# A change to a kernel

A Trainium2 kernel in Tile for eight cores. Each change is traced through the code before it is run; then its result is given, and at the end why.

## The inputs

From the reference program:

~~~python
kernel_name = 'mk_seq_postln_d2_jaxref_r8_e1020f'
~~~

The reference program's inputs, by name, type and shape, before any split over the cores:

~~~text
L0_attn_x: bfloat16 [16, 512, 128]
L0_attn_k1: bfloat16 [16, 128]
L0_attn_k2: bfloat16 [16, 128]
L0_attn_k3: bfloat16 [16, 128]
L0_attn_a1: bfloat16 [16, 64, 1]
L0_attn_a2: bfloat16 [16, 64, 1]
L0_attn_b1: bfloat16 [16, 64, 1]
L0_attn_b2: bfloat16 [16, 64, 1]
L0_attn_c: bfloat16 [16, 64, 1]
L0_attn_value_weight: bfloat16 [16, 128, 64]
L0_attn_output_weight: bfloat16 [16, 128, 64]
L0_ffn_Wr: bfloat16 [128, 8]
L0_ffn_br: bfloat16 [8]
L0_ffn_W1: bfloat16 [8, 128, 256]
L0_ffn_b1: bfloat16 [8, 256]
L0_ffn_W2: bfloat16 [8, 256, 128]
L0_ffn_b2: bfloat16 [8, 128]
L1_attn_Wqkv: bfloat16 [384, 128]
L1_attn_Wout: bfloat16 [128, 128]
L1_attn_Wpos: bfloat16 [16, 4]
L1_attn_coeffs: bfloat16 [4, 101]
L1_ffn_gate_w: bfloat16 [8, 128]
L1_ffn_shared_gate: bfloat16 [256, 128]
L1_ffn_shared_up: bfloat16 [256, 128]
L1_ffn_shared_down: bfloat16 [128, 256]
L1_ffn_r_gate: bfloat16 [8, 256, 128]
L1_ffn_r_up: bfloat16 [8, 256, 128]
L1_ffn_r_down: bfloat16 [8, 128, 256]
~~~

## The kernel

This version passes the check below.

~~~python
import numpy as np
import concourse.bass as bass
from concourse import mybir
BF = mybir.dt.bfloat16
FH = mybir.dt.float16
F32 = mybir.dt.float32
ACT = mybir.ActivationFunctionType
OP = mybir.AluOpType
AX = mybir.AxisListType
class Clock:
    def __init__(self):
        self.busy, self.dep, self.done = {}, 0.0, 0.0
    def op(self, eng, cost):
        t = max(self.busy.get(eng, 0.0), self.dep) + cost
        self.busy[eng] = t
        self.done = max(self.done, t + 0.2)
        return t
class Engine:
    def __init__(self, real, name, clock):
        self.real, self.name, self.clock = real, name, clock
    def cost(self, call, aps):
        n = max(int(np.prod(a.shape[1:])) for a in aps)
        if self.name == "T":
            return max(0.023, n * 0.000515)
        if self.name == "S":
            return n / 1400 + 0.15
        if self.name == "G":
            return 0.98 if n < 16 else n * (0.0004 if call == "memset" else 0.00196) + 0.06
        if call == "bn_stats":
            return 0.2
        wide = any(a.dtype == F32 for a in aps)
        rate = 960 if wide else (1920 if call == "tensor_tensor" else 3840)
        return n / rate + 0.065
    def __getattr__(self, call):
        f = getattr(self.real, call)
        def g(*args, **kw):
            aps = [a for a in list(args) + list(kw.values()) if hasattr(a, "shape") and hasattr(a, "dtype")]
            if self.name == "T":
                aps = [kw.get("rhs", aps[0])]
            if call != "dma_start":
                self.clock.op(self.name, self.cost(call, aps))
            return f(*args, **kw)
        return g
def input_shard_spec():
    c8 = ("core_a", "core_b", "hbm")
    return {
        "L0_attn_x": (c8, None, None),
        "L0_attn_a1": (c8, None, None),
        "L0_attn_a2": (c8, None, None),
        "L0_attn_b1": (c8, None, None),
        "L0_attn_b2": (c8, None, None),
        "L0_attn_c": (c8, None, None),
    }
def _pos_matrix():
    proto = np.linspace(0.0, 1.0, 64).astype(np.float32)
    d = np.abs(np.arange(-511, 513))
    d[-1] = 511
    rel = d.astype(np.float32) / np.float32(511)
    idx = np.clip(np.round(rel * np.float32(63)).astype(np.int64), 0, 63)
    m = np.zeros((64, 1024), np.float32)
    for t in range(64):
        k = idx - t
        m[t] = np.where(k >= 0, proto[np.maximum(k, 0)], 0.0)
    return m.astype(np.float16)
def kernel(tc, ins, outs):
    nc = tc.nc
    out = outs[0]
    Q = nc.sync
    clock = Clock()
    V, S, G, T = (Engine(e, n, clock) for e, n in ((nc.vector, "V"), (nc.scalar, "S"), (nc.gpsimd, "G"), (nc.tensor, "T")))
    with (
        tc.manual_schedule(),
        tc.sbuf_pool(name="cst", bufs=1) as cst,
        tc.sbuf_pool(name="wrk", bufs=2) as wrk,
        tc.psum_pool(name="ps", bufs=2) as ps,
        tc.tile_pool(name="dr", bufs=1, space=bass.MemoryType.DRAM) as drp,
    ):
        def const(shape, dt, name):
            return cst.tile(shape, dt, name=name, tag=name)
        def work(shape, dt, name, bufs=2):
            return wrk.tile(shape, dt, name=name, tag=name, bufs=bufs)
        def pw(shape, dt, name):
            return ps.tile(shape, dt, name=name, tag="w", bufs=2)
        def pq(shape, dt, name):
            return ps.tile(shape, dt, name=name, tag="qk", bufs=2)
        def py(shape, dt, name):
            return ps.tile(shape, dt, name=name, tag="y", bufs=1)
        def pv(shape, dt, name):
            return ps.tile(shape, dt, name=name, tag="pv", bufs=1)
        class Stream:
            def __init__(self, name, big, y, gx=(), gh=()):
                self.n, self.big, self.y = name, big, y
                self.gx, self.gh = gx, gh
                self.p = pq if big else pw
            def w(self, shape, dt, name, bufs=1):
                return wrk.tile(shape, dt, name=name, tag=name + self.n, bufs=bufs)
        ident = const([128, 128], BF, "ident")
        iotf = wrk.tile([128, 512], F32, name="iotf", tag="th", bufs=2)
        tri = const([128, 512], BF, "tri")
        identh = const([128, 128], FH, "identh")
        ones1 = const([128, 128], BF, "ones1")
        iw = const([128, 4, 8], F32, "iw")
        pcol = const([128, 1], F32, "pcol")
        mhalf = const([128, 4], F32, "mhalf")
        cblk = const([128, 2], FH, "cblk")
        warm = const([128, 1], F32, "warm")
        b1p = const([128, 256], BF, "b1p")
        b2 = const([128, 128], BF, "b2")
        qz = [const([128, 16, 256], BF, f"qz{i}") for i in range(2)]
        va = [const([128, 4, 16, 9], BF, f"va{i}") for i in range(2)]
        rm = const([128, 4], F32, "rm")
        def consts():
            G.memset(ident[:], 1.0)
            G.affine_select(out=ident[:], in_=ident[:], pattern=[[-1, 128]], compare_op=OP.is_equal, fill=0.0, base=0, channel_multiplier=1)
            G.iota(iotf[:], [[1, 512]], base=0, channel_multiplier=0, allow_small_or_imprecise_dtypes=True)
            G.memset(tri[:], 1.0)
            G.affine_select(out=tri[:], in_=tri[:], pattern=[[1, 512]], compare_op=OP.is_ge, fill=0.0, base=0, channel_multiplier=-1)
            G.iota(iw[:], [[0, 4], [-1, 8]], base=8, channel_multiplier=0, allow_small_or_imprecise_dtypes=True)
            G.iota(pcol[:], [[0, 1]], base=8, channel_multiplier=-1, allow_small_or_imprecise_dtypes=True)
            V.memset(warm[:], 0.0)
            S.activation(warm[:], warm[:], ACT.Sin)
            V.memset(ones1[:], 1.0)
            V.memset(mhalf[:], -0.5)
            V.memset(cblk[:], 0.0)
            V.memset(b1p[:], 0.0)
            V.memset(b2[:], 0.0)
            V.tensor_copy(identh[:], ident[:])
            V.tensor_reduce(rm[:], ident[:, 0:32].rearrange("p (h d) -> p h d", h=4), AX.X, OP.add)
        xin = ins["L0_attn_x"]
        xb = [const([128, 4, 128], BF, f"x{b}") for b in range(2)]
        sraw = const([5, 128], BF, "sraw")
        kraw = const([48, 128], BF, "kraw")
        vw = const([128, 16, 64], BF, "vw")
        owr = wrk.tile([128, 16, 64], BF, name="owr", tag="sl", bufs=2)
        cf = const([4, 64], BF, "cf")
        wpT = const([4, 16], BF, "wpT")
        posm = nc.inline_tensor(_pos_matrix())
        pm = wrk.tile([64, 1024], FH, name="pm", tag="th", bufs=2)
        wr = const([128, 8], BF, "wr")
        br = const([1, 8], BF, "br")
        b1r = b1p[0:8]
        def first_loads():
            for i, n in enumerate(("a1", "b1", "a2", "b2", "c")):
                Q.dma_start(out=sraw[i : i + 1, :], in_=ins["L0_attn_" + n].rearrange("h p o -> o (h p)"))
            Q.dma_start(out=xb[0][:], in_=xin[0].rearrange("(t p) w -> p t w", p=128))
            Q.dma_start(out=vw[:], in_=ins["L0_attn_value_weight"].rearrange("h w a -> w h a"))
            for i in range(3):
                Q.dma_start(out=kraw[16 * i : 16 * i + 16, :], in_=ins[f"L0_attn_k{i + 1}"][:, :])
            Q.dma_start(out=xb[1][:], in_=xin[1].rearrange("(t p) w -> p t w", p=128))
            Q.dma_start(out=owr[:], in_=ins["L0_attn_output_weight"].rearrange("h w a -> w h a"))
        def small_loads():
            G.dma_start(out=cf[:], in_=ins["L1_attn_coeffs"][:, 0:64])
            G.dma_start(out=wpT[:], in_=ins["L1_attn_Wpos"].rearrange("h f -> f h"), allow_slow_non_contiguous=True)
            G.dma_start(out=pm[:], in_=posm[:, :])
            G.dma_start(out=wr[:], in_=ins["L0_ffn_Wr"][:, :])
            G.dma_start(out=br[:], in_=ins["L0_ffn_br"][None, :])
            G.dma_start(out=b1r, in_=ins["L0_ffn_b1"][:, :])
            G.dma_start(out=b2[0:8, :], in_=ins["L0_ffn_b2"][:, :])
        w1 = const([128, 8, 128, 2], BF, "w1")
        w2 = const([128, 8, 2, 128], BF, "w2")
        wqr = const([128, 3, 128], BF, "wqr")
        wor = const([128, 128], BF, "wor")
        gwr = const([8, 128], BF, "gwr")
        graw = const([128, 9, 2, 128], BF, "graw")
        uraw = const([128, 9, 2, 128], BF, "uraw")
        draw = const([128, 9, 128, 2], BF, "draw")
        def load_w():
            Q.dma_start(out=w1[:], in_=ins["L0_ffn_W1"].rearrange("e d (p c) -> d e p c", c=2))
            Q.dma_start(out=w2[:], in_=ins["L0_ffn_W2"].rearrange("e (p c) d -> p e c d", c=2))
            Q.dma_start(out=wqr[:], in_=ins["L1_attn_Wqkv"].rearrange("(k p) d -> p k d", p=128))
            Q.dma_start(out=wor[:], in_=ins["L1_attn_Wout"][:, :])
            Q.dma_start(out=gwr[:], in_=ins["L1_ffn_gate_w"][:, :])
        def load_ffn1():
            Q.dma_start(out=graw[:, 0:8], in_=ins["L1_ffn_r_gate"].rearrange("e (p c) h -> p e c h", c=2))
            Q.dma_start(out=graw[:, 8], in_=ins["L1_ffn_shared_gate"].rearrange("(p c) h -> p c h", c=2))
            Q.dma_start(out=uraw[:, 0:8], in_=ins["L1_ffn_r_up"].rearrange("e (p c) h -> p e c h", c=2))
            Q.dma_start(out=uraw[:, 8], in_=ins["L1_ffn_shared_up"].rearrange("(p c) h -> p c h", c=2))
            Q.dma_start(out=draw[:, 0:8], in_=ins["L1_ffn_r_down"].rearrange("e h (p c) -> h e p c", c=2))
            Q.dma_start(out=draw[:, 8], in_=ins["L1_ffn_shared_down"].rearrange("h (p c) -> h p c", c=2))
        def evac(dst, src, eng):
            if eng is S:
                S.copy(dst, src)
            else:
                eng.tensor_copy(dst, src)
        def transposes(dst, srcs, ncol, eng=(V,), scale=None):
            n = len(srcs)
            for i in range(0, n, 4):
                m = min(4, n - i)
                p = pq([128, 4, ncol], BF, "tps")
                for j in range(m):
                    T.transpose(p[:, j, :], srcs[i + j], ident[0:ncol, 0:ncol])
                yield
                e = eng[(i // 4) % len(eng)]
                if scale is None:
                    evac(dst[:, i : i + m, :], p[:, 0:m, :], e)
                elif e is S:
                    S.activation(dst[:, i : i + m, :], p[:, 0:m, :], ACT.Copy, scale=scale)
                else:
                    e.tensor_scalar(dst[:, i : i + m, :], p[:, 0:m, :], scale, None, OP.mult)
        kT = const([128, 48], BF, "kT")
        owT = const([128, 8, 128], BF, "owT")
        def prep_ow():
            v = wrk.tile([128, 64, 16], BF, name="owp", tag="sl", bufs=2)
            G.tensor_copy(v[:], owr[:].rearrange("w h a -> w a h"))
            return transposes(owT, [v[:, 8 * k : 8 * k + 8, :].rearrange("p a h -> p (a h)") for k in range(8)], 128, (S,))
        eb = const([128, 16, 896], BF, "eb")
        fdr = drp.tile([16, 1024], BF, name="fdr")
        def prep_pos():
            wps = pw([64, 16], F32, "wps")
            T.matmul(wps[:], lhsT=cf[:], rhs=wpT[:], start=True, stop=True)
            wc = const([64, 16], FH, "wc")
            V.tensor_copy(wc[:], wps[:])
            fsb = wrk.tile([16, 1024], BF, name="fsb", tag="hr", bufs=1)
            for i in range(2):
                fps = pw([16, 512], F32, "fps")
                T.matmul(fps[:], lhsT=wc[:], rhs=pm[:, 512 * i : 512 * i + 512], start=True, stop=True)
                S.activation(fsb[:, 512 * i : 512 * i + 512], fps[:], ACT.Exp)
            Q.dma_start(out=fdr[:], in_=fsb[:])
        def load_eb():
            for h in range(16):
                a = fdr[h, 0:1023]
                src = bass.AP(a.tensor, a.offset, [[1, 128], [1, 896]])
                Q.dma_start(out=eb[:, h, :], in_=src)
        wT = const([128, 4, 128], BF, "wT")
        gwT = const([128, 8], BF, "gwT")
        def prep_attn1():
            p = pq([128, 4, 128], BF, "tps")
            for j in range(3):
                T.transpose(p[:, j, :], wqr[:, j, :], ident[:])
            T.transpose(p[:, 3, :], wor[:], ident[:])
            S.copy(wT[:], p[:])
            p2 = pq([128, 8], BF, "gwp")
            T.transpose(p2[:], gwr[:], ident[0:8, 0:8])
            S.copy(gwT[:], p2[:])
            yield
        gT = const([128, 18, 128], BF, "gT")
        uT = const([128, 18, 128], BF, "uT")
        dT = const([128, 18, 128], BF, "dT")
        def prep_ffn1():
            yield from transposes(gT, [graw[:, i // 2, i % 2, :] for i in range(18)], 128, (V, S))
            yield from transposes(uT, [uraw[:, i // 2, i % 2, :] for i in range(18)], 128, (V, S))
            yield from transposes(dT, [draw[:, i // 2, :, i % 2] for i in range(18)], 128, (V, S), scale=0.5)
        def layernorm(c, s, o, nt, eng, mp=None, run_=False):
            st = c.w([128, 4, 6], F32, "st")
            mv = c.w([128, 4, 2], F32, "mv")
            rs = c.w([128, 4], F32, "rs")
            nm = c.w([128, 4], F32, "nm")
            ve = c.w([128, 4], F32, "ve")
            for t in range(nt):
                V.bn_stats(st[:, t, :], s[:, t, :])
                if t % 2:
                    yield
            for t in range(nt):
                V.bn_aggr(mv[:, t, :], st[:, t, :])
            if mp is None:
                V.tensor_scalar(ve[:, 0:nt], mv[:, 0:nt, 1], 1e-5, None, OP.add)
            else:
                V.tensor_tensor(ve[:, 0:nt], mv[:, 0:nt, 1], mp[1][:, 0:nt], OP.mult)
                V.tensor_scalar(ve[:, 0:nt], ve[:, 0:nt], 1e-5, None, OP.add)
            G.tensor_tensor(rs[:, 0:nt], ve[:, 0:nt], mhalf[:, 0:nt], OP.pow)
            yield
            yield
            if mp is not None:
                V.tensor_tensor(rs[:, 0:nt], rs[:, 0:nt], mp[0][:, 0:nt], OP.mult)
            if S in eng:
                V.scalar_tensor_tensor(nm[:, 0:nt], mv[:, 0:nt, 0], -1.0, rs[:, 0:nt], OP.mult, OP.mult)
            for t in range(nt):
                e = eng[t % len(eng)]
                if e is S:
                    S.activation(o[:, t, :], s[:, t, :], ACT.Identity, scale=rs[:, t : t + 1], bias=nm[:, t : t + 1])
                else:
                    e.tensor_scalar(o[:, t, :], s[:, t, :], mv[:, t, 0:1], rs[:, t : t + 1], OP.subtract, OP.mult)
                if t % 2:
                    yield
        def transpose_x(c, dst, src, idn, dt, nt=4, eng=V):
            p = c.p([128, 4, 128], dt, "xtp")
            for t in range(nt):
                T.transpose(p[:, t, :], src[:, t, :], idn[:])
            yield
            evac(dst[:, 0 : 128 * nt].rearrange("p (t n) -> p t n", t=nt), p[:, 0:nt, :], eng)
        def xt_tile(c, name, dt):
            return wrk.tile([128, 512], dt, name=name, tag="xT" + c.n, bufs=2)
        vst = [wrk.tile([128, 4, 64, 16], BF, name=f"vs{b}", tag=("xm", "vs1")[b], bufs=1) for b in range(2)]
        vs = [[vst[b][:, t] for t in range(4)] for b in range(2)]
        x0T = [const([128, 512], BF, f"x0T{b}") for b in range(2)]
        x2T = [const([128, 512], FH, f"x2T{b}") for b in range(2)]
        zs = [const([128, 4, 48], F32, f"zs{b}") for b in range(2)]
        def l0x(c, b):
            xT = x0T[b]
            run(transpose_x(c, xT, xb[b], ident, BF, eng=S if b == 0 else V))
            yield
            z = c.p([128, 4, 48], F32, "z")
            for t in range(4):
                T.matmul(z[:, t, :], lhsT=xT[:, 128 * t : 128 * t + 128], rhs=kT[:], start=True, stop=True)
            V.tensor_copy(zs[b][:, :, 0:16], z[:, :, 0:16])
            V.tensor_scalar(zs[b][:, :, 16:48], z[:, :, 16:48], 20.0, -20.0, OP.min, OP.max)
            V.tensor_tensor(zc[b][:, 1], zs[b][:, :, 16:32], zs[b][:, :, 32:48], OP.subtract)
            yield
        def l0v(c, b, engines):
            xT = x0T[b]
            for t in range(4):
                p = c.p([128, 16, 64], F32, "vp")
                for h in (0, 8):
                    T.matmul(p[:, h : h + 8, :], lhsT=xT[:, 128 * t : 128 * t + 128], rhs=vw[:, h : h + 8, :], start=True, stop=True)
                evac(vs[b][t], p[:].rearrange("p h a -> p a h"), engines[t])
                yield
        zc = [const([128, 2, 4, 16], F32, f"zc{b}") for b in range(2)]
        cr = [const([128, 2, 4, 16], BF, f"cr{b}") for b in range(2)]
        p2c = const([128, 4, 8, 2], F32, "p2c")
        def l0c(b, gv):
            z = zs[b][:, :, 0:16].rearrange("p t (r h) -> p t r h", h=2)
            for t in range(4):
                V.tensor_tensor(zc[b][:, 0, t].rearrange("p (r h) -> p r h", h=2), z[:, t], gv[:, 0, t], OP.add)
            V.tensor_scalar(zc[b][:, 0], zc[b][:, 0], 20.0, -20.0, OP.min, OP.max)
            if b == 0:
                V.tensor_scalar(p2c[:].rearrange("p t r h -> p r t h"), gv[:, 1].rearrange("p t r h -> p r t h"), 20.0, -20.0, OP.min, OP.max)
            V.tensor_tensor(zc[b][:, 1], zc[b][:, 1], p2c[:].rearrange("p t r h -> p t (r h)"), OP.subtract)
            S.activation(cr[b][:], zc[b][:], ACT.Exp)
        class L0b:
            def __init__(self, b, y):
                self.b = b
                tag, n = (("msk", 1), ("pr", 6))[b]
                if b == 0:
                    cva = wrk.tile([128, 4, 64, 16], BF, name="cv", tag=tag, bufs=n)
                    self.cvs = [cva[:, t] for t in range(4)]
                else:
                    self.cvs = [wrk.tile([128, 64, 16], BF, name=f"cv{t}", tag=tag, bufs=n)[:] for t in range(4)]
                self.yf, self.o, self.p = y, {}, {}
            def den(self):
                c = cr[self.b]
                self.dp = pw([128, 4, 16], F32, "den")
                for t in range(4):
                    for u in range(t):
                        T.matmul(self.dp[:, t, :], lhsT=ones1[:], rhs=c[:, 0, u, :], start=(u == 0), stop=False)
                    T.matmul(self.dp[:, t, :], lhsT=tri[:, 0:128], rhs=c[:, 0, t, :], start=(t == 0), stop=False)
                    T.matmul(self.dp[:, t, :], lhsT=ident[:], rhs=c[:, 1, t, :], start=False, stop=True)
            def recip(self):
                rd = work([128, 4, 16], F32, "rd")
                V.reciprocal(rd[:], self.dp[:])
                rh = work([128, 4, 16], BF, "rh")
                V.tensor_copy(rh[:], rd[:])
                rdr = work([128, 2, 4, 8, 16], BF, "rdr", bufs=1)
                V.tensor_copy(rdr[:, 0], rh[:].unsqueeze(2).to_broadcast([128, 4, 8, 16]))
                V.tensor_tensor(rdr[:, 1], rd[:].unsqueeze(2).to_broadcast([128, 4, 8, 16]), rh[:].unsqueeze(2).to_broadcast([128, 4, 8, 16]), OP.subtract)
                rdp = pw([128, 512], F32, "rdp")
                for u in range(4):
                    for j in range(2):
                        T.matmul(rdp[:, 128 * u : 128 * u + 128], lhsT=rdr[:, j, u].rearrange("p a h -> p (a h)"), rhs=ident[:], start=(j == 0), stop=(j == 1))
                self.rden = work([128, 512], F32, "rden")
                S.copy(self.rden[:], rdp[:])
            def cv(self, t):
                V.tensor_tensor(self.cvs[t], vs[self.b][t], cr[self.b][:, 0, t : t + 1, :].to_broadcast([128, 64, 16]), OP.mult)
            def rv(self, t, eng):
                eng.tensor_tensor(vs[self.b][t], vs[self.b][t], cr[self.b][:, 1, t : t + 1, :].to_broadcast([128, 64, 16]), OP.mult)
            def res(self):
                self.y = self.yf([128, 4, 128], F32, "y0")
                for t in range(4):
                    T.matmul(self.y[:, t, :], lhsT=x0T[self.b][:, 128 * t : 128 * t + 128], rhs=ident[:], start=(t == 0), stop=False, skip_group_check=True)
            def cum(self, k, halves=(0, 1)):
                if 0 in halves:
                    self.p[k] = pq([128, 2, 512], F32, "cum")
                p = self.p[k]
                for j in halves:
                    kk = 2 * k + j
                    for t in range(4):
                        T.matmul(p[:, j, 128 * t : 512], lhsT=self.cvs[t][:, 8 * kk : 8 * kk + 8, :], rhs=tri[:, 0 : 512 - 128 * t],
                                 start=(t == 0), stop=False, skip_group_check=True)
                    for t in range(4):
                        T.matmul(p[:, j, 128 * t : 128 * t + 128], lhsT=vs[self.b][t][:, 8 * kk : 8 * kk + 8, :], rhs=ident[:],
                                 start=False, stop=(t == 3), skip_group_check=True)
            def omul(self, k):
                self.o[k] = o = work([128, 2, 512], BF, "o0", bufs=3)
                V.tensor_tensor(o[:], self.p[k][:], self.rden[:].unsqueeze(1).to_broadcast([128, 2, 512]), OP.mult)
            def ymm(self, k):
                for j in range(2):
                    for t in range(4):
                        T.matmul(self.y[:, t, :], lhsT=self.o[k][:, j, 128 * t : 128 * t + 128], rhs=owT[:, 2 * k + j, :],
                                 start=False, stop=(2 * k + j == 7), skip_group_check=True)
        def argmax8(c, l, nt):
            mx = c.w([128, 4], F32, "mx")
            V.tensor_reduce(mx[:, 0:nt], l[:, 0:nt, :], AX.X, OP.max)
            eq = c.w([128, 4, 8], F32, "eq")
            V.tensor_tensor(eq[:, 0:nt], l[:, 0:nt], mx[:, 0:nt].unsqueeze(2).to_broadcast([128, nt, 8]), OP.is_equal)
            V.tensor_tensor(eq[:, 0:nt], eq[:, 0:nt], iw[:, 0:nt], OP.mult)
            m2 = c.w([128, 4], FH, "m2")
            V.tensor_reduce(m2[:, 0:nt], eq[:, 0:nt], AX.X, OP.max)
            return mx, m2
        def bcast_T(c, col, nt, name):
            p = c.p([128, 512], F32, name)
            for t in range(nt):
                T.matmul(p[:, 128 * t : 128 * t + 128], lhsT=col[:, t : t + 1].to_broadcast([128, 128]), rhs=identh[:], start=True, stop=True)
            return p
        def ffn0(c, b, x1, x2, ln, e1):
            xT = xt_tile(c, "x1T", FH)
            yield from transpose_x(c, xT, x1, identh, FH, eng=e1)
            yield
            l = c.p([128, 4, 8], F32, "l0")
            for t in range(4):
                T.matmul(l[:, t, :], lhsT=xT[:, 128 * t : 128 * t + 128], rhs=wr[:], start=True, stop=False)
                T.matmul(l[:, t, :], lhsT=ones1[0:1, :], rhs=br[:], start=False, stop=True)
            yield
            mx, m2 = argmax8(c, l, 4)
            d = c.w([128, 4, 8], F32, "ld")
            V.tensor_tensor(d[:], l[:], mx[:].unsqueeze(2).to_broadcast([128, 4, 8]), OP.subtract)
            S.activation(d[:], d[:], ACT.Exp)
            yield
            ip = bcast_T(c, m2, 4, "idp")
            yield
            idx = work([128, 512], FH, "idx")
            evac(idx[:], ip[:], e1)
            dn = c.w([128, 4], F32, "dn")
            V.tensor_reduce(dn[:], d[:], AX.X, OP.add)
            mp = c.w([128, 4], F32, "mp")
            V.reciprocal(mp[:], dn[:])
            mq = c.w([128, 4], F32, "mq")
            V.tensor_tensor(mq[:], mp[:], mp[:], OP.mult)
            yield
            dg = work([128, 4, 128], FH, "dg", bufs=1)
            m = wrk.tile([128, 8, 512], FH, name="msk", tag="msk", bufs=1)
            xm = wrk.tile([128, 8, 512], FH, name="xm", tag="xm", bufs=1)
            ohT = work([128, 512], BF, "ohT", bufs=1)
            h = work([128, 2, 512], BF, "h0", bufs=1)
            pc = [c.p([128, 512], F32, "hp") for _ in range(2)]
            def hp(e):
                for i in range(2):
                    T.matmul(pc[i][:], lhsT=w1[:, e, :, i], rhs=xm[:, e, :], start=(e == 0), stop=False)
            for e in c.gx:
                V.tensor_scalar(m[:, e, :], idx[:], float(8 - e), None, OP.is_equal)
                G.tensor_tensor(xm[:, e, :], xT[:], m[:, e, :], OP.mult)
            order = [e for e in range(8) if e not in c.gx]
            for n, e in enumerate(order):
                V.tensor_scalar(m[:, e, :], idx[:], float(8 - e), None, OP.is_equal)
                V.tensor_tensor(xm[:, e, :], xT[:], m[:, e, :], OP.mult)
                if n:
                    hp(order[n - 1])
                if n < 4:
                    S.activation(dg[:, n, :], identh[:], ACT.Copy, scale=dn[:, n : n + 1])
                yield 0
            V.tensor_scalar(ohT[:], idx[:], pcol[:], None, OP.is_equal)
            hp(order[-1])
            for g in c.gx:
                hp(g)
            for i in range(2):
                T.matmul(pc[i][:], lhsT=b1p[:].rearrange("k (p c) -> k p c", c=2)[:, :, i], rhs=ohT[:], start=False, stop=True)
            yield
            y = c.y([128, 4, 128], F32, "y1")
            for t in range(4):
                T.matmul(y[:, t, :], lhsT=ohT[:, 128 * t : 128 * t + 128], rhs=b2[:], start=(t == 0), stop=False, skip_group_check=True)
                T.matmul(y[:, t, :], lhsT=dg[:, t, :], rhs=x1[:, t, :], start=False, stop=False, skip_group_check=True)
            for i in range(2):
                if i == 0 and e1 is S:
                    S.activation(h[:, i, :], pc[i][:], ACT.Relu)
                else:
                    V.tensor_scalar(h[:, i, :], pc[i][:], 0.0, None, OP.max)
            yield 0
            yield from select_out(c, y, h, m, lambda e, i: w2[:, e, i, :], 4)
            yield 0
            for _ in layernorm(c, y, x2, 4, ln, (mp, mq)):
                yield 0
            yield
        def select_out(c, y, h, m, w, nt):
            n = 128 * nt
            order = [e for e in range(8) if e not in c.gh] + list(c.gh)
            hms = {}
            def hm_(e):
                hms[e] = work([128, 2, 512], BF, "hmg" if e in c.gh else "hm", bufs=2)
                (G if e in c.gh else V).tensor_tensor(hms[e][:, :, 0:n], h[:, :, 0:n], m[:, e : e + 1, 0:n].to_broadcast([128, 2, n]), OP.mult)
            def ym_(e, last):
                for i in range(2):
                    for t in range(nt):
                        T.matmul(y[:, t, :], lhsT=hms[e][:, i, 128 * t : 128 * t + 128], rhs=w(e, i),
                                 start=False, stop=(last and i == 1), skip_group_check=True)
            for e in c.gh:
                hm_(e)
            for k, e in enumerate(order):
                if e not in c.gh:
                    hm_(e)
                if k:
                    ym_(order[k - 1], False)
                yield 0
            ym_(order[-1], True)
        def qkv(c, b, x2, res, e1):
            xT = x2T[b]
            yield from transpose_x(c, xT, x2, identh, FH, eng=e1)
            yield
            xR = xt_tile(c, "x2R", FH)
            V.tensor_copy(xR[:].rearrange("p (t n) -> p t n", t=4), xT[:].rearrange("p (t n) -> p t n", t=4)[:, :, ::-1])
            qT = work([128, 512], BF, "qT")
            kT_ = work([128, 512], BF, "kT_")
            p = c.p([128, 512], F32, "qp")
            T.matmul(p[:], lhsT=wT[:, 0, :], rhs=xT[:], start=True, stop=True)
            yield
            evac(qT[:], p[:], V)
            if b == 0:
                for h in range(4):
                    V.tensor_scalar(qz[0][:, h, :], qT[:, 0:256], rm[:, h : h + 1], None, OP.mult)
                load_qz(0, qT, 4)
                load_qz(1, qT)
            p = c.p([128, 512], F32, "qp")
            T.matmul(p[:], lhsT=wT[:, 1, :], rhs=xR[:], start=True, stop=True)
            res.extend((qT, kT_, va[b]))
            yield
            evac(kT_[:], p[:], e1)
            p = c.p([128, 4, 128], F32, "vp1")
            for t in range(4):
                T.matmul(p[:, t, :], lhsT=xR[:, 128 * t : 128 * t + 128], rhs=wT[:, 2, :], start=True, stop=True)
            yield
            evac(va[b][:, :, :, 0:8], p[:].rearrange("p t (h d) -> p t h d", h=16), e1)
            res.append(True)
            yield
        def load_qz(qh, qT, h0=0):
            for h in range(h0, 16):
                Q.dma_start(out=qz[qh][8 * h : 8 * h + 8, h, :], in_=qT[8 * h : 8 * h + 8, 256 * qh : 256 * qh + 256])
        SC = float(8.0 ** -0.5)
        ready = set()
        units = [(b, qh, h0, jt) for b in range(2) for qh in range(2) for h0 in (0, 4, 8, 12) for jt in range(4)]
        sc, pr, acc = {}, {}, {}
        r = [[], []]
        def u_scores(n):
            b, qh, h0, jt = units[n]
            sc[n] = pq([128, 4, 256], F32, "sc")
            for i in (0, 2):
                T.matmul(sc[n][:, i : i + 2, :], lhsT=r[b][1][:, 128 * jt : 128 * jt + 128],
                         rhs=qz[qh][:, h0 + i : h0 + i + 2, :], start=True, stop=True)
        def u_exp(n):
            pr[n] = work([128, 4, 256], BF, "pr", bufs=6)
            S.activation(pr[n][:], sc.pop(n)[:], ACT.Exp, scale=SC)
        def on_pool(n):
            return n % 8 in (1, 4, 6)
        def u_bias(n):
            b, qh, h0, jt = units[n]
            off = 384 - 128 * jt + 256 * qh
            (G if on_pool(n) else V).tensor_tensor(pr[n][:], pr[n][:], eb[:, h0 : h0 + 4, off : off + 256], OP.mult)
        def u_values(n):
            b, qh, h0, jt = units[n]
            if n % 16 == 0:
                acc[0] = pv([128, 2, 16, 9], F32, "acc")
            a, p = acc[0], pr.pop(n)
            for i in range(4):
                for it in range(2):
                    T.matmul(a[:, it, h0 + i, :], lhsT=p[:, i, 128 * it : 128 * it + 128], rhs=r[b][2][:, jt, h0 + i, :],
                             start=(n % 16 == 0 and i == 0 and it == 0), stop=(jt == 3), skip_group_check=True)
            if n % 16 == 15:
                rc = work([128, 2, 16], F32, "rc")
                V.reciprocal(rc[:], a[:, :, :, 8])
                V.tensor_tensor(o1[b][:, 2 * qh : 2 * qh + 2, :].rearrange("p t (h d) -> p t h d", h=16), a[:, :, :, 0:8],
                                rc[:].unsqueeze(3).to_broadcast([128, 2, 16, 8]), OP.mult)
                ready.add((b, qh))
        class Attn:
            def __init__(self, before):
                self.before, self.s, self.e, self.m, self.v = before, {}, {}, {}, -1
            def scores(self, n):
                clock.dep = self.e.get(n - 2, 0.0)
                u_scores(n)
                self.s[n] = clock.busy["T"] + 0.2
            def exps(self):
                self.scores(0)
                for n in range(len(units)):
                    while self.v < n - 6:
                        self.vals.step()
                    self.before(n)
                    if n + 1 < len(units):
                        self.scores(n + 1)
                    clock.dep = self.s[n]
                    u_exp(n)
                    self.e[n] = clock.busy["S"] + 0.2
                    yield self.e[n] - 0.9
            def biases(self):
                for n in range(len(units)):
                    while n not in self.e:
                        yield
                    yield self.e[n]
                    u_bias(n)
                    self.m[n] = clock.busy["G" if on_pool(n) else "V"] + 0.2
            def values(self):
                for n in range(len(units)):
                    while n not in self.m:
                        if n in self.e:
                            self.bias.step()
                        yield
                    yield self.m[n]
                    u_values(n)
                    self.v = n
            def chains(self, now):
                self.exp, self.bias, self.vals = (Chain(g, now) for g in (self.exps(), self.biases(), self.values()))
                return [self.exp, self.bias, self.vals]
        class Chain:
            def __init__(self, gen, ready=0.0, late=0.0):
                self.gen, self.ready, self.late, self.live = gen, ready, late, True
            def step(self):
                clock.dep = clock.done = self.ready
                try:
                    at = next(self.gen)
                    self.ready = at or max(clock.done, self.ready + 0.3)
                except StopIteration:
                    self.live = False
        def merge(chains, until=None):
            while any(c.live for c in (chains if until is None else [until])):
                min((c for c in chains if c.live), key=lambda c: c.ready + c.late).step()
        def proj(c, b, o1, x3, t0, nt, eng, e1):
            oT = xt_tile(c, "oT", BF)
            yield from transpose_x(c, oT, o1[:, t0 : t0 + nt], ident, BF, nt, e1)
            yield
            p = c.y([128, 4, 128], F32, "yp")
            for t in range(nt):
                T.matmul(p[:, t, :], lhsT=oT[:, 128 * t : 128 * t + 128], rhs=wT[:, 3, :], start=True, stop=False)
                T.matmul(p[:, t, :], lhsT=x2T[b][:, 128 * (t0 + t) : 128 * (t0 + t) + 128], rhs=identh[:], start=False, stop=True)
            yield
            yield from layernorm(c, p, x3[:, t0 : t0 + nt], nt, eng)
            yield
        def ffn1_tiles():
            return (
                wrk.tile([128, 8, 512], FH, name="msk", tag="msk", bufs=1),
                wrk.tile([128, 8, 512], FH, name="xm", tag="xm", bufs=1),
                work([128, 2, 512], BF, "h0", bufs=1),
                work([128, 2, 512], BF, "hr", bufs=1),
            )
        def ffn1(c, x3, fin, t0, nt, eng, e1, tiles):
            n = 128 * nt
            x3v = x3[:, t0 : t0 + nt]
            xT = xt_tile(c, "x3T", FH)
            yield from transpose_x(c, xT, x3v, identh, FH, nt, e1)
            yield
            l = c.p([128, 4, 8], F32, "l1")
            for t in range(nt):
                T.matmul(l[:, t, :], lhsT=xT[:, 128 * t : 128 * t + 128], rhs=gwT[:], start=True, stop=True)
            yield
            mx, m2 = argmax8(c, l, nt)
            sg = c.w([128, 4], F32, "sg")
            S.activation(sg[:, 0:nt], mx[:, 0:nt], ACT.Tanh, scale=0.5)
            sgh = c.w([128, 4], FH, "sgh")
            V.tensor_scalar(sgh[:, 0:nt], sg[:, 0:nt], 0.5, 0.5, OP.mult, OP.add)
            y = c.y([128, 4, 128], F32, "y2")
            for t in range(nt):
                T.matmul(y[:, t, :], lhsT=xT[:, 128 * t : 128 * t + 128], rhs=identh[:], start=(t == 0), stop=False, skip_group_check=True)
            yield
            ip = bcast_T(c, m2, nt, "idp")
            sp = bcast_T(c, sgh, nt, "scp")
            yield
            idx = work([128, 512], FH, "idx")
            evac(idx[:, 0:n], ip[:, 0:n], e1)
            xsT = xt_tile(c, "xsT", FH)
            V.tensor_tensor(xsT[:, 0:n], xT[:, 0:n], sp[:, 0:n], OP.mult)
            tiles.extend(ffn1_tiles() if not tiles else ())
            m, xm, hs, hr = (i[:, :, 128 * t0 : 128 * t0 + n] for i in tiles)
            yield
            class Glu:
                def __init__(self, ci, h):
                    self.ci, self.h = ci, h
                    self.g = c.p([128, 512], F32, "gp")
                    self.u = c.p([128, 512], F32, "up")
                def mm(self, e, xx, first, last):
                    T.matmul(self.g[:, 0:n], lhsT=gT[:, 2 * e + self.ci, :], rhs=xx, start=first, stop=last)
                    T.matmul(self.u[:, 0:n], lhsT=uT[:, 2 * e + self.ci, :], rhs=xx, start=first, stop=last)
                def act(self):
                    self.th = work([128, 512], F32, "th")
                    S.activation(self.th[:, 0:n], self.g[:, 0:n], ACT.Tanh, scale=0.5)
                def mul(self):
                    sl = work([128, 512], F32, "sl")
                    V.scalar_tensor_tensor(sl[:, 0:n], self.th[:, 0:n], 1.0, self.g[:, 0:n], OP.add, OP.mult)
                    V.tensor_tensor(self.h[:, self.ci, 0:n], sl[:, 0:n], self.u[:, 0:n], OP.mult)
            def mask(e, eng):
                V.tensor_scalar(m[:, e, 0:n], idx[:, 0:n], float(8 - e), None, OP.is_equal)
                eng.tensor_tensor(xm[:, e, 0:n], xsT[:, 0:n], m[:, e, 0:n], OP.mult)
            vm = iter([e for e in range(8) if e not in c.gx])
            def masks(k):
                for _ in range(k):
                    e = next(vm, None)
                    if e is not None:
                        mask(e, V)
            g = Glu(0, hs)
            g.mm(8, xT[:, 0:n], True, True)
            for e in c.gx:
                mask(e, G)
            yield
            g.act()
            masks(2)
            yield
            g.mul()
            yield
            g = Glu(1, hs)
            g.mm(8, xT[:, 0:n], True, True)
            masks(2)
            yield
            g.act()
            masks(2)
            yield
            g.mul()
            yield
            order = [e for e in range(8) if e not in c.gx] + list(c.gx)
            for ci in range(2):
                g = Glu(ci, hr)
                for k, e in enumerate(order):
                    g.mm(e, xm[:, e, 0:n], k == 0, k == 7)
                    if ci == 0:
                        masks(1)
                    if ci == 0 and k in (2, 4):
                        for t in range(nt):
                            T.matmul(y[:, t, :], lhsT=hs[:, k // 4, 128 * t : 128 * t + 128], rhs=dT[:, 16 + k // 4, :],
                                     start=False, stop=False, skip_group_check=True)
                    if k % 2:
                        yield
                g.act()
                yield
                g.mul()
                yield
            yield from select_out(c, y, hr, m, lambda e, i: dT[:, 2 * e + i, :], nt)
            yield
            yield from layernorm(c, y, fin, nt, eng)
            yield
        pending = []
        def send(b, fin, t0, nt):
            ev_ = work([128, 8, 256], BF, "ev", bufs=2)
            with tc.collective(replica_groups=[list(range(8))], shared_outs=[ev_[:]], sems=1) as cc:
                (recv,) = cc.sems
                cc.remote_dma_broadcast_einops(ev_[:], fin[:, 0:nt].rearrange("p t w -> p (t w)"), remote_sem=recv, repeat="R p f -> S p R f")
                cc.wait_inc(recv, 16, acquire=[ev_[:]])
            o = out.rearrange("(r b) (t p) w -> b t p r w", b=2, p=128)[b]
            e = ev_[:].rearrange("p r (t w) -> t p r w", t=nt)
            pending.extend((o[t0 + t], e[t]) for t in range(nt))
        def flush(engines):
            for i, (o, e) in enumerate(pending):
                engines[i % len(engines)].dma_start(out=o, in_=e)
            pending.clear()
        def drive(main, side, k, drain=True):
            for m in main:
                for _ in range(k if m is None else m):
                    next(side, None)
            if drain:
                for _ in side:
                    pass
        def run(g):
            for _ in g:
                pass
        def chain(*gs):
            for g in gs:
                yield from g
        x1 = [const([128, 4, 128], FH, f"x1_{b}") for b in range(2)]
        x2 = [const([128, 4, 128], FH, f"x2_{b}") for b in range(2)]
        x3 = [const([128, 4, 128], FH, f"x3_{b}") for b in range(2)]
        o1 = [const([128, 4, 128], BF, f"o1_{b}") for b in range(2)]
        fin = [const([128, 4, 128], BF, f"fin{i}") for i in range(4)]
        A = Stream("a", True, pv, (4,), (6,))
        B = Stream("b", False, pv)
        C = Stream("b", False, py)
        D = Stream("b", False, py, (4,), (6,))
        F = Stream("a", False, py, (1, 4, 6), (2, 6))
        def tail(c, b, f, t0, nt, eng, e1, tiles):
            while any((b, (t0 + t) // 2) not in ready for t in range(nt)):
                yield
            yield from proj(c, b, o1[b], x3[b], t0, nt, eng, e1)
            yield from ffn1(c, x3[b], fin[f], t0, nt, eng, e1, tiles)
            for t in range(0, nt, 2):
                send(b, fin[f][:, t : t + 2], t0 + t, 2)
        MAGIC = 12582912.0
        TWOPI = 2 * np.pi
        if True:
            first_loads()
            consts()
            abp = pw([128, 5], BF, "abp")
            T.transpose(abp[:], sraw[:], ident[0:5, 0:5])
            abf = const([128, 5], F32, "abf")
            V.tensor_scalar(abf[:, 0:4:2], abp[:, 0:4:2], float(1.0 / (511.0 * TWOPI)), None, OP.mult)
            V.tensor_scalar(abf[:, 1:4:2], abp[:, 1:4:2], float(1.0 / TWOPI), None, OP.mult)
            small_loads()
            lx = l0x(B, 0)
            sinv = []
            for f in range(2):
                sarg = wrk.tile([128, 512], F32, name="sarg", tag="pr", bufs=6)
                skk = wrk.tile([128, 512], F32, name="skk", tag="pr", bufs=6)
                sv = wrk.tile([128, 512], FH, name="sinv", tag="o0", bufs=3)
                V.tensor_scalar(sarg[:], iotf[:], abf[:, 2 * f : 2 * f + 1], abf[:, 2 * f + 1 : 2 * f + 2], OP.mult, OP.add)
                V.tensor_scalar(skk[:], sarg[:], MAGIC, None, OP.add)
                V.scalar_tensor_tensor(skk[:], skk[:], MAGIC, sarg[:], OP.subtract, OP.subtract)
                S.activation(sv[:], skk[:], ACT.Sin, scale=float(-TWOPI))
                sinv.append(sv)
                if f == 0:
                    next(lx)
                    V.tensor_copy(cblk[0:64, 0:1], abp[0:64, 4:5])
                    V.tensor_copy(cblk[64:128, 1:2], abp[64:128, 4:5])
            S.activation(warm[:], warm[:], ACT.Exp)
            run(transposes(kT[:].rearrange("p (o k) -> p o k", o=1), [kraw[:]], 48))
            lx1 = l0x(B, 1)
            lv = l0v(A, 0, [S, V, S, V])
            next(lv)
            pps = pw([128, 4, 2, 2], F32, "pps")
            for f in range(2):
                for t in range(4):
                    T.matmul(pps[:, t, f, :], lhsT=sinv[f][:, t * 128 : t * 128 + 128], rhs=cblk[:], start=True, stop=True)
            mine = const([128, 16], F32, "mine")
            V.tensor_copy(mine[:], pps[:].rearrange("p t f h -> p (t f h)"))
            gat = const([128, 8, 16], F32, "gat")
            with tc.collective(replica_groups=[list(range(8))], shared_outs=[gat[:]], sems=1) as cc:
                (recv,) = cc.sems
                cc.remote_dma_broadcast_einops(gat[:], mine[:], remote_sem=recv, repeat="R p f -> S p R f")
                cc.wait_inc(recv, 16, acquire=[gat[:]])
            gv = gat[:].rearrange("p r (t f h) -> p f t r h", t=4, f=2)
            ow = prep_ow()
            for i in range(2):
                G.memset(va[i][:, :, :, 8:9], 1.0)
            for h in (0, 8):
                G.memset(qz[0][:, h : h + 8], 0.0)
            next(lx)
            next(lx1)
            next(lv)
            next(lx1)
            next(lv)
            l0c(0, gv)
            next(lv)
            l0c(1, gv)
            lv1 = l0v(A, 1, [S, S, S, S])
            b0, b1 = L0b(0, py), L0b(1, pv)
            b0.den()
            b0.cv(0)
            b0.rv(0, G)
            b0.recip()
            b0.cv(1)
            next(lv1)
            next(lv1)
            b0.rv(1, G)
            b0.cv(2)
            b0.cv(3)
            run(ow)
            b0.rv(2, V)
            b0.rv(3, V)
            next(lv1)
            next(lv1)
            b1.den()
            for t in range(2):
                b1.cv(t)
                b1.rv(t, G)
            b0.res()
            b0.cum(0)
            b0.cum(1)
            prep_pos()
            load_w()
            load_ffn1()
            load_eb()
            b0.omul(0)
            b0.ymm(0)
            b1.cv(2)
            b1.rv(2, G)
            b0.cum(2)
            b0.omul(1)
            b1.cv(3)
            b1.rv(3, G)
            b0.ymm(1)
            b1.recip()
            b0.cum(3)
            b0.omul(2)
            b0.ymm(2)
            b1.res()
            b1.cum(0)
            b0.omul(3)
            b0.ymm(3)
            ln0 = layernorm(F, b0.y, x1[0], 4, [S])
        def l0_rest():
            for k in range(1, 4):
                b1.cum(k, (0,))
                yield
                b1.cum(k, (1,))
                yield
                b1.omul(k - 1)
                yield
                b1.ymm(k - 1)
                yield
            b1.omul(3)
            yield
            b1.ymm(3)
            yield
            yield from layernorm(B, b1.y, x1[1], 4, [S])
            yield
        def zero_qz1():
            for h in (0, 8):
                G.memset(qz[1][:, h : h + 8], 0.0)
            yield
        run(prep_attn1())
        now = max(clock.busy.values())
        first = Chain(chain(ln0, zero_qz1(), ffn0(F, 0, x1[0], x2[0], [S], S), qkv(F, 0, x2[0], r[0], V)), now)
        side = Chain(chain(l0_rest(), prep_ffn1()), now, 0.5)
        merge([first, side], first)
        merge([side])
        last, state = [], [0]
        def before(n):
            if n + 1 == 32:
                while len(r[1]) < 4:
                    side.step()
            if n >= 16 and r[1] and not state[0]:
                load_qz(0, r[1][0])
                state[0] = 1
            if n + 1 == 32:
                load_qz(1, r[1][0])
        now = max(clock.busy.values())
        main = Attn(before).chains(now)
        side = Chain(chain(ffn0(C, 1, x1[1], x2[1], [V], V), qkv(C, 1, x2[1], r[1], V), tail(C, 0, 0, 0, 4, [V], V, [])), now, -0.6)
        merge(main + [side], main[2])
        end = Chain(tail(A, 1, 2, 2, 2, [S], S, last), main[2].ready)
        merge([side])
        flush([Q])
        merge([Chain(tail(D, 1, 1, 0, 2, [V], V, last), main[2].ready), end])
        flush([Q, S])
~~~

## The check

Each version is built for the chip and then run in the instruction-level simulator with its race detector on. The run must end, and the outputs must be finite and agree with the reference within bounds. A version can fail by a data race, a semaphore race, a deadlock, NaN or inf, wrong values, a read of memory that it has not written, or a refusal by the build. The simulator fills memory that was never written with NaN and refuses most reads of bytes that still belong to an earlier tile. Tile gives a tile its slot at its first write; tiles of one tag take their slots in the order in which the code first writes them, while other ready work may be reordered; a deadlock over slots is found when the kernel is built.

## Change 1, to the kernel above

~~~diff
--- before.py
+++ after.py
@@ -161,8 +161,8 @@
         wqr = const([128, 3, 128], BF, "wqr")
         wor = const([128, 128], BF, "wor")
         gwr = const([8, 128], BF, "gwr")
-        graw = const([128, 9, 2, 128], BF, "graw")
-        uraw = const([128, 9, 2, 128], BF, "uraw")
+        graw = wrk.tile([128, 9, 2, 128], BF, name="graw", tag="ev", bufs=2)
+        uraw = wrk.tile([128, 9, 2, 128], BF, name="uraw", tag="ev", bufs=2)
         draw = const([128, 9, 128, 2], BF, "draw")
         def load_w():
             Q.dma_start(out=w1[:], in_=ins["L0_ffn_W1"].rearrange("e d (p c) -> d e p c", c=2))
@@ -237,6 +237,8 @@
         uT = const([128, 18, 128], BF, "uT")
         dT = const([128, 18, 128], BF, "dT")
         def prep_ffn1():
+            while "l0" not in ready:
+                yield
             yield from transposes(gT, [graw[:, i // 2, i % 2, :] for i in range(18)], 128, (V, S))
             yield from transposes(uT, [uraw[:, i // 2, i % 2, :] for i in range(18)], 128, (V, S))
             yield from transposes(dT, [draw[:, i // 2, :, i % 2] for i in range(18)], 128, (V, S), scale=0.5)
@@ -415,6 +417,8 @@
             mq = c.w([128, 4], F32, "mq")
             V.tensor_tensor(mq[:], mp[:], mp[:], OP.mult)
             yield
+            while b and ("ffn0", b - 1) not in ready:
+                yield
             dg = work([128, 4, 128], FH, "dg", bufs=1)
             m = wrk.tile([128, 8, 512], FH, name="msk", tag="msk", bufs=1)
             xm = wrk.tile([128, 8, 512], FH, name="xm", tag="xm", bufs=1)
@@ -454,6 +458,7 @@
                     V.tensor_scalar(h[:, i, :], pc[i][:], 0.0, None, OP.max)
             yield 0
             yield from select_out(c, y, h, m, lambda e, i: w2[:, e, i, :], 4)
+            ready.add(("ffn0", b))
             yield 0
             for _ in layernorm(c, y, x2, 4, ln, (mp, mq)):
                 yield 0
@@ -608,12 +613,13 @@
             yield
             yield from layernorm(c, p, x3[:, t0 : t0 + nt], nt, eng)
             yield
-        def ffn1_tiles():
+        def ffn1_tiles(nt):
+            x, n = "" if nt == 4 else "h", 128 * nt
             return (
-                wrk.tile([128, 8, 512], FH, name="msk", tag="msk", bufs=1),
-                wrk.tile([128, 8, 512], FH, name="xm", tag="xm", bufs=1),
-                work([128, 2, 512], BF, "h0", bufs=1),
-                work([128, 2, 512], BF, "hr", bufs=1),
+                wrk.tile([128, 8, n], FH, name="msk" + x, tag="msk" + x, bufs=1),
+                wrk.tile([128, 8, n], FH, name="xm" + x, tag="xm" + x, bufs=1),
+                work([128, 2, n], BF, "h0" + x, bufs=1),
+                work([128, 2, n], BF, "hr" + x, bufs=1),
             )
         def ffn1(c, x3, fin, t0, nt, eng, e1, tiles):
             n = 128 * nt
@@ -641,8 +647,7 @@
             evac(idx[:, 0:n], ip[:, 0:n], e1)
             xsT = xt_tile(c, "xsT", FH)
             V.tensor_tensor(xsT[:, 0:n], xT[:, 0:n], sp[:, 0:n], OP.mult)
-            tiles.extend(ffn1_tiles() if not tiles else ())
-            m, xm, hs, hr = (i[:, :, 128 * t0 : 128 * t0 + n] for i in tiles)
+            m, xm, hs, hr = (i[:, :, 0:n] for i in ffn1_tiles(tiles))
             yield
             class Glu:
                 def __init__(self, ci, h):
@@ -868,6 +873,7 @@
             yield
             b1.ymm(3)
             yield
+            ready.add("l0")
             yield from layernorm(B, b1.y, x1[1], 4, [S])
             yield
         def zero_qz1():
@@ -876,10 +882,11 @@
             yield
         run(prep_attn1())
         now = max(clock.busy.values())
-        first = Chain(chain(ln0, zero_qz1(), ffn0(F, 0, x1[0], x2[0], [S], S), qkv(F, 0, x2[0], r[0], V)), now)
-        side = Chain(chain(l0_rest(), prep_ffn1()), now, 0.5)
-        merge([first, side], first)
-        merge([side])
+        first = Chain(chain(ln0, zero_qz1(), ffn0(F, 0, x1[0], x2[0], [S], S), qkv(A, 0, x2[0], r[0], V)), now)
+        side = Chain(chain(l0_rest(), ffn0(C, 1, x1[1], x2[1], [V], V), qkv(C, 1, x2[1], r[1], V), tail(C, 0, 0, 0, 4, [V], V, 4)), now, 0.4)
+        prep = Chain(prep_ffn1(), now, 1.0)
+        merge([first, side, prep], first)
+        merge([prep])
         last, state = [], [0]
         def before(n):
             if n + 1 == 32:
@@ -892,10 +899,10 @@
                 load_qz(1, r[1][0])
         now = max(clock.busy.values())
         main = Attn(before).chains(now)
-        side = Chain(chain(ffn0(C, 1, x1[1], x2[1], [V], V), qkv(C, 1, x2[1], r[1], V), tail(C, 0, 0, 0, 4, [V], V, [])), now, -0.6)
+        side.late = -0.6
         merge(main + [side], main[2])
-        end = Chain(tail(A, 1, 2, 2, 2, [S], S, last), main[2].ready)
-        merge([side])
+        end = Chain(tail(A, 1, 2, 0, 2, [S], S, 2), main[2].ready)
+        merge([side, end], side)
         flush([Q])
-        merge([Chain(tail(D, 1, 1, 0, 2, [V], V, last), main[2].ready), end])
+        merge([Chain(tail(D, 1, 1, 2, 2, [V], V, 4), main[2].ready), end])
         flush([Q, S])
~~~

### Trace

1. Hunks in order.
   - `graw`, `uraw` leave `cst` for tag "ev" (bufs=2).
   - `prep_ffn1` spins until "l0" is in `ready`.
   - `ffn0` with b=1 spins until `("ffn0", 0)`, which is added after `select_out`.
   - `ffn1_tiles(nt)` makes either full tiles or half tiles under the new tags mskh, xmh, h0h, hrh. `ffn1` slices them 0:n.
   - `l0_rest` adds "l0".
   - The first merge now has three chains. b=0's `qkv` moves to Stream A (tag qk). Stream C's `ffn0` for b=1 joins the side chain.
   - `end` takes t0=0 and D takes t0=2; `end` also steps while side finishes.

2. Space, in bytes per partition.
   - cst without graw and uraw: eb 28672, qz 16384, gT/uT/dT 13824, w1+w2 8192, draw 4608, fin 4096, x1/x2/x3/o1 8192, x0T+x2T 4096, va 2304, xb, vw and owT 2048 each, zs 1536, zc 1024, tri 1024, wT 1024, and small tiles 5376, giving 106496.
   - wrk: th 4096, sl 4096, hr 2048, xm 8192, vs1 8192, msk 8192, pr 12288, o0 6144, rd+rh 768, rdr 2048, rden 4096, xTa/xTb 4096, stream statistics 1408, idx 2048, dg+ohT 2048, h0 2048, hm+hmg 8192, qT+kT_ 4096, rc 256, ev 2×4608=9216, half tiles 4096+4096+1024+1024=10240. Sum 103808.
   - Total 210304. The Trainium skill's SBUF page leaves about 208 KiB, 212992, after the descriptor scratch. It fits with more than 2,500 to spare. PSUM tags are unchanged: w 2 banks, qk 4, y 1, pv 1.

3. "ev" order: graw and uraw are written in `load_ffn1`, and the first `ev_` comes in a tail, after `merge([prep])`. Every transpose that reads graw and uraw is therefore issued before any `send`. `shared_outs=[ev_[:]]` puts the collective's landing zone under the tile's dependencies, and all cores run the same order. How peers learn that the slot is free lies inside the collective and is not printed; slot reuse there is not new, since four sends share two slots.

4. Can F and C fight over tag "w"? Both use `pw`. F holds both slots as `pc` from `hp(order[0])` until the relu into `h`. If C's `xtp` transpose were issued in between, TensorE would wait on a slot freed only by F's later matmuls behind it: a deadlock. The gate in `ffn0` stands after `xtp`, `l0` and `idp`, so it does not prevent this. The Clock model must decide, counted from now=0.

5. F's steps: bn pairs end 0.6 and 1.2; the pow makes it 2.38; then 2.68, 3.65, 4.33. `zero_qz1` costs two memsets of 0.88, so 6.29. Transpose 6.82, evac 7.54, logits 7.92, argmax 8.61, idp 9.08, idx 9.79. The first mask step charges three GpSimd products of 1.06, so ready is 13.18. There the first `hp` is issued and the window opens. The next steps are at about 13.9, 15.6, 16.3 and 17.2. The last issues ten 512-column matmuls, 2.64, so the relu step comes at about 20.1.

6. Side's steps, key = ready + 0.4. Each `cum` half takes 0.92, `omul` 1.13, `ymm` 0.53. Keys run 0.4, 1.5, 2.6, 4.0, 4.7, 5.8, 7.0, 8.3, 9.0, 10.4, 11.5, 12.9, then `omul(3)` 13.6, `ymm(3)` 15.4, and "l0" with the first statistics at 16.2. The layernorm then runs at 17.1, 18.0, 19.2, 19.5 and 20.2; the closing `yield` of `l0_rest` is near 20.9; C's first transpose is near 21.2.

7. So C's first `pw` write follows F's relu by about 1 us of model time. Could prep shift it? Prep starts with "l0" at about 16.2 and adds at most one 0.264 transpose group ahead of F's matmul burst; its S and V evacuations delay side as well. The relu moves to perhaps 20.4. The order stands, although by a narrow margin. After the relu F no longer uses `pw`, because its `qkv` uses A.

8. Single-buffer tags dg, msk, xm, ohT, h0: C passes `while b and ("ffn0", b - 1) not in ready` only after F's `select_out` has issued its last `ym_`, so every older reader precedes C's writes. Tag "y": C's `y1` is first written eight mask steps later, while F's layernorm of the old one needs about seven steps. Even if a little is outstanding, those reads sit on V and S and do not need C's blocked matmul, as long as no evacuation that waits on TensorE work behind it is issued ahead of them.

9. Tag "qk" between prep and A's `qkv`: each writes a tile in one step and evacuates it at the start of its next, before writing another. Each chain thus holds one of two slots over a yield, and its own evacuation, already issued, frees one. Prep waits for "l0", added after the last `omul`, so `cum` tiles are out of the way. No cycle follows with slots from the free pool.

10. Attention: `before` steps side until `len(r[1])` is 4; if `qkv` for b=1 ran early the loop is empty. `load_qz(0, r[1][0])` still waits for n>=16, past the qh=0 scores of b=0. qT has two slots for two tiles. qz[1] is zeroed in the first chain before b=0's `load_qz(1, qT)`.

11. Tail concurrency: C uses pw, py and the "b" tags; `end` uses pq, pv and the "a" tags. Masks differ by suffix: C passes 4, `end` passes 2, and D passes 4 after C finished. Shared hm, bufs=2: chain C holding hm_k and A holding hm_j, a new hm waits for `ym_` of hm_k, which is next on TensorE and does not depend on the waiting VectorE write. It resolves. th is written by act and read one step later, one per chain.

12. Indices: `end` uses fin[2] and reads o1[1][:, 0:2], gated by ready (1,0); D uses fin[1], rows 2:4, gated by (1,1). x3 halves are disjoint and `send(b, ..., t0 + t, 2)` places them accordingly. A slice of 0:256 fits the half tiles. Could `end` send before `flush([Q])`, needing a third ev? Side has run its tail through the second half of attention, so it should finish well ahead of an `end` that starts only at main's close.

13. Names: `ready` is created before any generator runs; "l0" and ("ffn0", b) do not collide with (b, qh). The tag "h0h" is distinct from "h0".

14. Weighing: no certain fault was found. The riskiest new access is C's transpose into tag "w" beside F's two `pc` tiles; the printed costs place it after the relu into `h`, and the layernorm steps following `ready.add("l0")` supply the distance. Slot deadlock is the leading residual risk, then the space margin of about 2,500 bytes. The forecast is a pass.

Verdict before the run: it passes the check (chance of passing: 72 in 100).

### Result

The version passed the check.

## Why change 1 passed

A near version deadlocked:

~~~text
concourse.bass_interp.DeadlockException: Deadlock detected!
Tile tps_636 (needed by I-637, InstMatmult from kernel.py::42) is waiting for a slot of tag 'qk' of pool 'ps' (bufs=2); all of that tag's slots are held by cum_582, cum_625.
If the tiles on a line above must be live at the same time, raise bufs= for their tag or give some of them another tag.
Core 0, ins I-638, InstMatmult from kernel.py::42 deadlocked waiting for instruction I-637, InstMatmult from kernel.py::42 to start in instruction I-638
Core 0, ins I-639, InstMatmult from kernel.py::42 deadlocked waiting for instruction I-638, InstMatmult from kernel.py::42 to start in instruction I-639
~~~

From that version to this one:

~~~diff
--- before.py
+++ after.py
@@ -238,4 +238,6 @@
         dT = const([128, 18, 128], BF, "dT")
         def prep_ffn1():
+            while "l0" not in ready:
+                yield
             yield from transposes(gT, [graw[:, i // 2, i % 2, :] for i in range(18)], 128, (V, S))
             yield from transposes(uT, [uraw[:, i // 2, i % 2, :] for i in range(18)], 128, (V, S))
@@ -416,4 +418,6 @@
             V.tensor_tensor(mq[:], mp[:], mp[:], OP.mult)
             yield
+            while b and ("ffn0", b - 1) not in ready:
+                yield
             dg = work([128, 4, 128], FH, "dg", bufs=1)
             m = wrk.tile([128, 8, 512], FH, name="msk", tag="msk", bufs=1)
@@ -455,4 +459,5 @@
             yield 0
             yield from select_out(c, y, h, m, lambda e, i: w2[:, e, i, :], 4)
+            ready.add(("ffn0", b))
             yield 0
             for _ in layernorm(c, y, x2, 4, ln, (mp, mq)):
@@ -869,4 +874,5 @@
             b1.ymm(3)
             yield
+            ready.add("l0")
             yield from layernorm(B, b1.y, x1[1], 4, [S])
             yield
~~~

The tightest place is tag "qk", two slots. `b1.cum(k, (0,))` takes the second slot while the previous `cum` is still unread, so both stay held until `b1.omul(k - 1)` is issued on VectorE and runs.

The near version let `prep_ffn1` start at once. The message shows `tps_636` waiting while `cum_582` and `cum_625` hold both slots, with later matmuls stuck behind it on TensorE. The message does not name the VectorE side. The printed costs give it: in model time prep's first transposes come after the first `cum` half, prep's key is then about 2.39, and the side chain's `omul` key is about 2.71. The transposes' VectorE evacuation is thus issued ahead of the `omul` that would free a slot.

In this version `while "l0" not in ready: yield` holds prep back, and `ready.add("l0")` stands after `b1.omul(3)` and `b1.ymm(3)`. By then every reader of a `cum` tile has been issued. The base kernel needs no such guard: its `side = Chain(chain(l0_rest(), prep_ffn1()), now, 0.5)` starts prep only after `l0_rest` has ended, so no transpose of prep can come before `b1.omul(3)`.

The rule, from the message and the code: two live tiles fill the tag, and in-order queues must not put a slot's release behind its waiter. Tile finds this at build.

On a chip. No chip run of this version is shown, and a pass in the simulator leaves that open.

The trace in hindsight. The forecast was right. Step 9 decided it: "added after the last `omul`, so `cum` tiles are out of the way". That is the guard the near version lacked.

Step 2 recounts to 106496 + 103808 = 210304 bytes, more than 2,500 spare; step 5 agrees when the chains are interleaved at the printed costs, and so does step 6 up to the layernorm step at 20.2. The last two figures of step 6 are too early: F's relu, issued at about 20.1, first takes ScalarE for 0.52, so the closing `yield` comes near 21.7 and C's first transpose near 22.0. The margin in step 7 is therefore nearer 1.9 us than 1 us, and its conclusion stands.

Step 7's shift of the relu to "perhaps 20.4" and step 12's "should finish well ahead" are estimates, and step 3's peer handshake rests on unprinted lines. The pass settles the tag "w" doubt for this build and simulation only.

To carry over. When interleaved generators share a two-slot PSUM tag, find each moment when one chain holds both slots and check that no other chain can issue its tile, and that tile's evacuation, ahead of the release.
